# Self-attention value product and routed-expert scatter: finer semaphore waits

A Trainium2 kernel in raw Bass, reviewed for correctness before it was run.

## The reference

~~~python
import numpy as np
import jax
import jax.numpy as jnp
def _softmax(x, axis=-1):
    return jax.nn.softmax(x, axis=axis)
def _gelu(x):
    return jax.nn.gelu(x, approximate=True)
def _silu(x):
    return jax.nn.silu(x)
def _sigmoid(x):
    return jax.nn.sigmoid(x)
def _layernorm(x, axis=-1, eps=1e-05):
    m = jnp.mean(x, axis=axis, keepdims=True)
    v = jnp.var(x, axis=axis, keepdims=True)
    return (x - m) / jnp.sqrt(v + eps)
def _scatter_add(tgt, idx, src, axis=0):
    return tgt.at[idx].add(src)
def _segment_sum(src, seg, n):
    return jax.ops.segment_sum(src, seg, n)
kernel_name = 'mk_xattn_ffn_d1_seqx_r4_092552'
def setup_inputs(seed: int=0):
    np.random.seed(seed)
    _w = jnp.asarray
    def _rec_inputs():
        import jax
        import jax.numpy as jnp
        _rk = jax.random.key(seed)
        x = 7.22e-05 + 1 * jax.random.normal(jax.random.fold_in(_rk, 1), (4, 512, 512), jnp.float32)
        _lenS = 512 - jax.random.randint(jax.random.fold_in(_rk, 7), (4,), 0, max(1, 512 // 4) + 1, jnp.int32)
        _lenS2 = 512 - jax.random.randint(jax.random.fold_in(_rk, 8), (4,), 0, max(1, 512 // 4) + 1, jnp.int32)
        _ctx_1024P = jax.random.normal(jax.random.fold_in(_rk, 11), (4, 16, 256), jnp.float32)
        _ctx_1024c = jax.random.dirichlet(jax.random.fold_in(_rk, 511), 0.3 * jnp.ones((16,), jnp.float32), (4, 512))
        _ctx_1024t = jnp.einsum('bsk,bkd->bsd', _ctx_1024c, _ctx_1024P)
        _ctx_1024t = _ctx_1024t * jax.lax.rsqrt(jnp.mean(jnp.square(_ctx_1024t)) + 1e-12) * 0.953939
        ctx_1024 = 2.81802e-05 + 1.00001 * (_ctx_1024t + 0.3 * jax.random.normal(jax.random.fold_in(_rk, 611), (4, 512, 256), jnp.float32))
        return (x, ctx_1024)
    x, ctx_1024 = _rec_inputs()
    def _L0_xattn_setup():
        import jax, jax.numpy as jnp
        import numpy as np
        key = jax.random.key(seed)
        ks = jax.random.split(key, 6)
        B, L, N, C, D = (8, 128, 512, 256, 128)
        return {'teacher_logits': jax.random.normal(ks[0], (B, L, N), dtype=jnp.float32), 'teacher_features': jax.random.normal(ks[1], (B, N, C), dtype=jnp.float32), 'Wq': jax.random.normal(ks[2], (D, C), dtype=jnp.float32) * (1.0 / np.sqrt(C)), 'bq': jnp.zeros((D,), dtype=jnp.float32), 'Wk': jax.random.normal(ks[3], (D, C), dtype=jnp.float32) * (1.0 / np.sqrt(C)), 'bk': jnp.zeros((D,), dtype=jnp.float32)}
    _L0_xattn_all = _L0_xattn_setup()
    _L0_xattn_in = {k: v for k, v in _L0_xattn_all.items() if k in ('Wq', 'bq', 'Wk', 'bk')}
    del _L0_xattn_all
    def _L0_ffn_setup():
        import jax, jax.numpy as jnp
        import numpy as np
        B, S, D = (2, 512, 512)
        H, HD = (16, 128)
        E, K, I = (16, 6, 352)
        SI = 704
        EPS = 1e-06
        def rmsnorm(x, w):
            v = jnp.mean(jnp.square(x), axis=-1, keepdims=True)
            return x * jax.lax.rsqrt(v + EPS) * w
        key = jax.random.key(seed)
        ks = jax.random.split(key, 14)
        s = 0.02
        return {'hidden_states': jax.random.normal(ks[0], (B, S, D), jnp.float32), 'ln1_w': jnp.ones((D,), jnp.float32), 'ln2_w': jnp.ones((D,), jnp.float32), 'wq': jax.random.normal(ks[1], (D, H * HD), jnp.float32) * s, 'wk': jax.random.normal(ks[2], (D, H * HD), jnp.float32) * s, 'wv': jax.random.normal(ks[3], (D, H * HD), jnp.float32) * s, 'wo': jax.random.normal(ks[4], (H * HD, D), jnp.float32) * s, 'gate_w': jax.random.normal(ks[5], (E, D), jnp.float32) * s, 'eg_w': jax.random.normal(ks[6], (E, I, D), jnp.float32) * s, 'eu_w': jax.random.normal(ks[7], (E, I, D), jnp.float32) * s, 'ed_w': jax.random.normal(ks[8], (E, D, I), jnp.float32) * s, 'sg_w': jax.random.normal(ks[9], (SI, D), jnp.float32) * s, 'su_w': jax.random.normal(ks[10], (SI, D), jnp.float32) * s, 'sd_w': jax.random.normal(ks[11], (D, SI), jnp.float32) * s}
    _L0_ffn_all = _L0_ffn_setup()
    _L0_ffn_in = {k: v for k, v in _L0_ffn_all.items() if k in ('ln1_w', 'ln2_w', 'wq', 'wk', 'wv', 'wo', 'gate_w', 'eg_w', 'eu_w', 'ed_w', 'sg_w', 'su_w', 'sd_w')}
    del _L0_ffn_all
    return {'x': x, 'ctx_1024': ctx_1024, 'L0_xattn_Wq': _L0_xattn_in['Wq'], 'L0_xattn_bq': _L0_xattn_in['bq'], 'L0_xattn_Wk': _L0_xattn_in['Wk'], 'L0_xattn_bk': _L0_xattn_in['bk'], 'L0_ffn_ln1_w': _L0_ffn_in['ln1_w'], 'L0_ffn_ln2_w': _L0_ffn_in['ln2_w'], 'L0_ffn_wq': _L0_ffn_in['wq'], 'L0_ffn_wk': _L0_ffn_in['wk'], 'L0_ffn_wv': _L0_ffn_in['wv'], 'L0_ffn_wo': _L0_ffn_in['wo'], 'L0_ffn_gate_w': _L0_ffn_in['gate_w'], 'L0_ffn_eg_w': _L0_ffn_in['eg_w'], 'L0_ffn_eu_w': _L0_ffn_in['eu_w'], 'L0_ffn_ed_w': _L0_ffn_in['ed_w'], 'L0_ffn_sg_w': _L0_ffn_in['sg_w'], 'L0_ffn_su_w': _L0_ffn_in['su_w'], 'L0_ffn_sd_w': _L0_ffn_in['sd_w']}
def reference(x, ctx_1024, L0_xattn_Wq, L0_xattn_bq, L0_xattn_Wk, L0_xattn_bk, L0_ffn_ln1_w, L0_ffn_ln2_w, L0_ffn_wq, L0_ffn_wk, L0_ffn_wv, L0_ffn_wo, L0_ffn_gate_w, L0_ffn_eg_w, L0_ffn_eu_w, L0_ffn_ed_w, L0_ffn_sg_w, L0_ffn_su_w, L0_ffn_sd_w):
    import jax
    import jax.numpy as jnp
    def _L0_xattn_ref(teacher_logits, teacher_features, Wq, bq, Wk, bk):
        import jax, jax.numpy as jnp
        import numpy as np
        query = jnp.einsum('bnc,dc->bnd', teacher_features, Wq) + bq
        key = jnp.einsum('bnc,dc->bnd', teacher_features, Wk) + bk
        energy = jnp.einsum('bnd,bmd->bnm', query, key)
        attention = jax.nn.softmax(energy, axis=-1)
        x_m = jnp.einsum('bln,bmn->blm', teacher_logits, attention)
        return x_m
    def _L0_ffn_ref(hidden_states, ln1_w, ln2_w, wq, wk, wv, wo, gate_w, eg_w, eu_w, ed_w, sg_w, su_w, sd_w):
        import jax, jax.numpy as jnp
        import numpy as np
        B, S, D = (2, 512, 512)
        H, HD = (16, 128)
        E, K, I = (16, 6, 352)
        SI = 704
        EPS = 1e-06
        def rmsnorm(x, w):
            v = jnp.mean(jnp.square(x), axis=-1, keepdims=True)
            return x * jax.lax.rsqrt(v + EPS) * w
        b, s, d = hidden_states.shape
        x = hidden_states
        h = rmsnorm(x, ln1_w)
        q = (h @ wq).reshape(b, s, H, HD)
        k = (h @ wk).reshape(b, s, H, HD)
        v = (h @ wv).reshape(b, s, H, HD)
        scores = jnp.einsum('bqhd,bkhd->bhqk', q, k) / np.sqrt(HD).astype(np.float32)
        causal = jnp.tril(jnp.ones((s, s), bool))
        scores = jnp.where(causal, scores, jnp.float32(-1000000000.0))
        attn = jax.nn.softmax(scores, axis=-1)
        ao = jnp.einsum('bhqk,bkhd->bqhd', attn, v).reshape(b, s, H * HD) @ wo
        x = x + ao
        h = rmsnorm(x, ln2_w)
        t = h.reshape(-1, d)
        T = t.shape[0]
        logits = t @ gate_w.T
        probs = jax.nn.softmax(logits, axis=-1)
        topv, topi = jax.lax.top_k(probs, K)
        topv = topv / jnp.sum(topv, axis=-1, keepdims=True)
        cw = jnp.zeros((T, E), t.dtype).at[jnp.arange(T)[:, None], topi].add(topv)
        g = jnp.einsum('td,eid->eti', t, eg_w)
        u = jnp.einsum('td,eid->eti', t, eu_w)
        hh = jax.nn.silu(g) * u
        routed = jnp.einsum('eti,edi,te->td', hh, ed_w, cw)
        shared = jax.nn.silu(t @ sg_w.T) * (t @ su_w.T) @ sd_w.T
        out = x + (routed + shared).reshape(b, s, d)
        return out
    x = x + _L0_xattn_ref(_layernorm(x, axis=-1), ctx_1024, L0_xattn_Wq, L0_xattn_bq, L0_xattn_Wk, L0_xattn_bk)
    x = x + _L0_ffn_ref(_layernorm(x, axis=-1), L0_ffn_ln1_w, L0_ffn_ln2_w, L0_ffn_wq, L0_ffn_wk, L0_ffn_wv, L0_ffn_wo, L0_ffn_gate_w, L0_ffn_eg_w, L0_ffn_eu_w, L0_ffn_ed_w, L0_ffn_sg_w, L0_ffn_su_w, L0_ffn_sd_w)
    return x
_drawn_inputs = setup_inputs
def setup_inputs(seed=0):
    import zlib
    import numpy as np
    out = dict(_drawn_inputs(seed))
    spreads = {'L0_xattn_bq': (0.0, 0.1),
     'L0_xattn_bk': (0.0, 2.0),
     'L0_ffn_ln1_w': (1.0, 0.6),
     'L0_ffn_ln2_w': (1.0, 0.6)}
    factors = {'L0_ffn_wq': 8.0,
     'L0_ffn_wk': 8.0,
     'L0_ffn_gate_w': 8.0,
     'L0_ffn_eg_w': 6.943,
     'L0_ffn_eu_w': 6.789,
     'L0_ffn_ed_w': 6.789,
     'L0_ffn_sg_w': 8.0,
     'L0_ffn_su_w': 8.0,
     'L0_ffn_sd_w': 8.0}
    for name, (base, spread) in spreads.items():
        noise = np.random.default_rng([zlib.crc32(name.encode()), seed]).standard_normal(out[name].shape)
        drawn = base * np.exp(spread * noise) if base else spread * noise
        out[name] = jnp.asarray(drawn.astype(out[name].dtype))
    for name, factor in factors.items():
        out[name] = (out[name] * factor).astype(out[name].dtype)
    return out
~~~

## The kernel before

This version passed the check below.

Parts that the change does not touch are left out, as marked.

~~~python
from contextlib import ExitStack
import concourse.bass as bass
from concourse import mybir
F32 = mybir.dt.float32
F32R = mybir.dt.float32r
BF16 = mybir.dt.bfloat16
I32 = mybir.dt.int32
U32 = mybir.dt.uint32
ALU = mybir.AluOpType
ACT = mybir.ActivationFunctionType
AX = mybir.AxisListType
P = 128
NB = 4
S = 512
D = 512
DC = D // P
C = 256
CC = C // P
ST = S // P
T = NB * S
TT = T // P
H = 16
HD = 128
HP = H // 2
E = 16
TOPK = 6
I = 352
NSH = 2
NE = E + NSH
IT = [(0, 128), (128, 128), (256, 96)]
BT = 256
NBLOCKS = (T * TOPK + E * (BT - 1)) // BT // 2 * 2 + 2
SLOTS = NBLOCKS * BT
NEXP = NBLOCKS + 4
LN_EPS = 1e-5
RMS_EPS = 1e-6
MASKED = -1e30
ONE = 1
# ... lines 39 to 42 left out
def counting(sem):
# ... lines 44 to 47 left out
    return counters, count
def constants(nc, sem, ident, ident16, causal, neg_half, eps):
    made = sem("const_made")
    with nc.Block() as block:
        @block.gpsimd
        def _(pool):
            nc.gpsimd.memset(ident[:], 0.0).then_inc(made, 1)
            nc.gpsimd.memset(causal[:], 0.0).then_inc(made, 1)
            nc.gpsimd.memset(neg_half[:], -0.5).then_inc(made, 1)
# ... lines 57 to 63 left out
            pool.wait_ge(made, 7)
            nc.gpsimd.tensor_copy(ident16[:], ident[:]).then_inc(made, 1)
def cross_attention(nc, sem, ps, ident, neg_half, eps, HS, hT, x, ctxT, wqkT, bqk, ln1, spill):
    NU = 2
    n_of = lambda g, u: NU * g + u
    with ExitStack() as ctx:
        sb = lambda name, shape, dt=F32: ctx.enter_context(nc.sbuf_tensor(name, shape, dt))
        counters, count = counting(sem)
        X = [sb(f"x_{u}", [P, ST, S]) for u in range(NU)]
# ... lines 73 to 150 left out
        def _(pe):
# ... lines 152 to 156 left out
            with pe.Fori(0, NB // NU) as g:
                for u in range(NU):
# ... lines 159 to 167 left out
                    for i in range(ST):
                        pe.wait_ge(dve_xn, ONE + ST * n + i + 1)
                        pe.wait_ge(dve_t, ONE + tiles + max(i - 1, 0))
                        transposed(norm, i)
                    pe.wait_ge(dve_qk, ONE + 2 * n + 2)
# ... lines 173 to 177 left out
                    for i in range(ST):
                        pe.wait_ge(dve_nrm, ONE + ST * n + i + 1)
                        pe.wait_ge(dve_t, ONE + tiles + ST + i - 1)
                        transposed(prob, i)
                    pe.wait_ge(dve_t, ONE + tiles + 2 * ST)
                    pe.wait_ge(dve_x1, ONE + ST * n)
                    for i in range(ST):
# ... lines 185 to 190 left out
                    for i in range(ST):
                        pe.wait_ge(dve_h, ONE + ST * n + i + 1)
                        pe.wait_ge(dve_t, ONE + tiles + 2 * ST + i - 1)
                        transposed(norm, i)
        @block.scalar
        def _(act):
            act.wait_ge(ld_w, 48)
            nc.scalar.copy(w_s[0][:], w_raw[:]).then_inc(act_w, 1)
            with act.Fori(0, NB // NU) as g:
                for u in range(NU):
# ... lines 201 to 208 left out
                    for i in range(ST):
                        act.wait_ge(pe_t, ONE + tiles + i + 1)
                        nc.scalar.copy(xT[0][:, :, i * P:(i + 1) * P],
                                       ps[4 + i % 2][:].rearrange("p (j t) -> p j t", j=ST)).then_inc(act_t, 1)
                    for i in range(ST):
                        act.wait_ge(dve_max, ONE + ST * n + i + 1)
                        nc.scalar.activation(prob[:, i, :], ps[2 + i % 2][:], ACT.Exp, bias=negmax[:, i:i + 1],
                                             accum_out=rsum[:, i:i + 1]).then_inc(act_exp, 1)
                    for i in range(ST):
                        act.wait_ge(pe_t, ONE + tiles + ST + i + 1)
                        nc.scalar.copy(aT[0][:, :, i * P:(i + 1) * P],
                                       ps[4 + i % 2][:].rearrange("p (j t) -> p j t", j=ST)).then_inc(act_t, 1)
                    for i in range(ST):
                        act.wait_ge(pe_t, ONE + tiles + 2 * ST + i + 1)
                        nc.scalar.copy(hT[0][:, :, bass.ds((ST * n + i) * P, P)],
                                       ps[4 + i % 2][:].rearrange("p (j t) -> p j t", j=DC)).then_inc(act_t, 1)
        @block.vector
        def _(dve):
# ... lines 227 to 235 left out
            def low_of_tile(lo, hi, i, done):
                dve.wait_ge(act_t, ONE + done)
                nc.vector.tensor_tensor(lo, ps[4 + i % 2][:].rearrange("p (j t) -> p j t", j=ST),
                                        hi.bitcast(F32), ALU.subtract).then_inc(dve_t, 1)
            dve.wait_ge(ld_w, 48)
            dve.wait_ge(act_w, 1)
# ... lines 242 to 293 left out
def self_attention(nc, sem, ps, ident, ident16, causal, HS, hT, wqk, wv, wo):
    STEPS = 2 * NB
    VG = TT // 2
    with ExitStack() as ctx:
        sb = lambda name, shape, dt=F32: ctx.enter_context(nc.sbuf_tensor(name, shape, dt))
# ... lines 299 to 302 left out
        wo_s = [sb(f"wo_{s}", [P, 2, D], F32R) for s in ("hi", "lo")]
        v_s = [sb(f"v_{s}", [P, TT, 2 * HD], F32R) for s in ("hi", "lo")]
        qkT = [sb(f"qkT_{s}", [P, 2, S], F32R) for s in ("hi", "lo")]
        prob = sb("prob", [P, ST, S])
        pT = [sb(f"pT_{s}", [P, ST, S], F32R) for s in ("hi", "lo")]
        oT = [sb(f"oT_{s}", [P, S], F32R) for s in ("hi", "lo")]
        negmax = sb("negmax", [P, 2, ST])
# ... lines 310 to 314 left out
        TILES = list(reversed(range(ST)))
        ps_o = ps_t[0]
        SCALE = float(HD) ** -0.5
        width = [max(2, i + 1) * P for i in range(ST)]
        first = [0, P, 2 * P, 2 * P]
        ld_raw = [sem(f"ld_raw{r}") for r in range(2)]
        pool_hi, pool_lo, pool_0 = count("pool_hi"), count("pool_lo"), sem("pool_0")
        pe_qk, act_qk, dve_qk = count("pe_qk"), count("act_qk"), count("dve_qk")
        pe_v, act_v, dve_v = count("pe_v"), count("act_v"), count("dve_v")
        pe_s, dve_max, act_exp = count("pe_s"), count("dve_max"), count("act_exp")
        pe_t, act_t, dve_t = count("pe_t"), count("act_t"), count("dve_t")
        pe_o, act_o, dve_o = count("pe_o"), count("act_o"), count("dve_o")
        dve_ri, pe_w, dve_acc = count("dve_ri"), count("pe_w"), count("dve_acc")
        JOBS, EARLY = 4, 2
        flat_qk = [[w[:].rearrange("p a c n -> p (a c n)") for w in wqk_s[hh]] for hh in range(2)]
        flat_v = [w[:].rearrange("p c n -> p (c n)") for w in wv_s]
        flat_o = [w[:].rearrange("p a n -> p (a n)") for w in wo_s]
# ... lines 332 to 344 left out
        def _(pool):
            for counter in counters:
                nc.gpsimd.sem_inc(counter, ONE)
            for buf in oT + wo_s:
                nc.gpsimd.memset(buf[:].bitcast(F32), 0.0).then_inc(pool_0, 1)
            for buf in pT:
                nc.gpsimd.memset(buf[:].bitcast(F32), 0.0).then_inc(pool_0, 1)
            nc.gpsimd.memset(rinv[:], 0.0).then_inc(pool_0, 1)
# ... lines 353 to 362 left out
            with pool.Fori(0, HP) as g:
                for job in range(JOBS):
# ... lines 365 to 373 left out
                    split(job % 2, [flat_qk[1], flat_o, flat_qk[0], flat_v][job], EARLY + JOBS * g + job)
        @block.tensor
        def _(pe):
            def project(hh, b, m, c):
                last = matmul3(nc, ps_p[m][:], [w[:, m, c, :] for w in wqk_s[hh]],
                               [h[:, c, b * S:(b + 1) * S] for h in hT], c == 0, c == DC - 1)
                if c == DC - 1:
                    last.then_inc(pe_qk, 1)
            def output(s, i, n):
                hh = (s - 1) % STEPS // NB
                matmul3(nc, ps_w[i][:], [o[:, i * P:(i + 1) * P] for o in oT], [w[:, hh, :] for w in wo_s],
                        True, True).then_inc(pe_w, 1)
            pe.wait_ge(pool_0, 8)
# ... lines 387 to 390 left out
            with pe.Fori(0, HP) as g:
                pe.wait_ge(pool_lo, ONE + JOBS * g + 2)
                for v in range(VG):
# ... lines 394 to 397 left out
                    for k in range(2):
                        for c in range(DC):
                            last = matmul3(nc, ps_p[v % 2][:, k * 2 * HD:(k + 1) * 2 * HD],
                                           [h[:, c, (2 * v + k) * P:(2 * v + k + 1) * P] for h in hT],
                                           [w[:, c, :] for w in wv_s], c == 0, c == DC - 1)
                    last.then_inc(pe_v, 1)
                for s in range(STEPS):
                    hh, b = s // NB, s % NB
                    n = STEPS * g + s
                    nxt = ((s + 1) % STEPS // NB, (s + 1) % NB)
                    pe.wait_ge(dve_qk, ONE + 2 * n + 2)
                    for i in TILES:
                        if s == 0 and i == 1:
                            pe.wait_ge(dve_v, ONE + VG * g + VG)
                        matmul3(nc, ps_s[i][:, 0:width[i]], [q[:, 0, i * P:(i + 1) * P] for q in qkT],
                                [k[:, 1, 0:width[i]] for k in qkT], True, False)
                        nc.tensor.matmul(ps_s[i][:, i * P:(i + 1) * P], ident16[:], causal[:],
                                         start=False, stop=True).then_inc(pe_s, 1)
                    pe.wait_ge(dve_o, ONE + n)
                    if s == 1:
                        pe.wait_ge(pool_lo, ONE + JOBS * g + 4)
                    for i in range(ST):
                        output(s, i, n)
                    if s + 1 == NB:
                        pe.wait_ge(pool_lo, ONE + JOBS * g + 3)
                    elif s + 1 == STEPS:
                        pe.wait_ge(pool_lo, ONE + JOBS * g + 5)
                    pe.wait_ge(act_exp, ONE + ST * n + ST)
                    for c in range(DC):
                        project(*nxt, 0, c)
                    for k, i in enumerate(TILES):
                        if k < 2:
                            pe.wait_ge(dve_acc, ONE + ST * n + 3 + k)
                        else:
                            pe.wait_ge(dve_t, ONE + ST * n + k - 1)
                        for j in range(i + 1):
                            last = nc.tensor.transpose(ps_t[k % 2][:, j * P:(j + 1) * P], prob[:, i, j * P:(j + 1) * P], ident[:])
                        last.then_inc(pe_t, 1)
                        for c in [(), (0, 1), (2,), (3,)][k]:
                            project(*nxt, 1, c)
                    pe.wait_ge(dve_t, ONE + ST * n + ST)
                    for j in range(ST):
                        last = matmul3(nc, ps_o[:, first[j]:S],
                                       [v[:, b * ST + j, hh * HD:(hh + 1) * HD] for v in v_s],
                                       [p[:, j, first[j]:S] for p in pT], j == 0, j == ST - 1)
                    last.then_inc(pe_o, 1)
            pe.wait_ge(dve_o, ONE + STEPS * HP)
            for i in range(ST):
                output(0, i, STEPS * HP)
        @block.scalar
        def _(act):
            def high_qk(m, done):
                act.wait_ge(pe_qk, ONE + done)
                nc.scalar.mul(qkT[0][:, m, :], ps_p[m][:], SCALE if m == 0 else 1.0).then_inc(act_qk, 1)
            act.wait_ge(pool_0, 8)
            high_qk(0, 1)
            high_qk(1, 2)
            with act.Fori(0, HP) as g:
                for v in range(VG):
                    act.wait_ge(pe_v, ONE + VG * g + v + 1)
                    nc.scalar.copy(v_s[0][:, 2 * v:2 * v + 2, :],
                                   ps_p[v % 2][:].rearrange("p (k n) -> p k n", k=2)).then_inc(act_v, 1)
                for s in range(STEPS):
                    n = STEPS * g + s
                    for k, i in enumerate(TILES):
                        act.wait_ge(dve_max, ONE + ST * n + k + 1)
                        nc.scalar.activation(prob[:, i, 0:(i + 1) * P], ps_s[i][:, 0:(i + 1) * P], ACT.Exp,
                                             bias=negmax[:, s % 2, i:i + 1],
                                             accum_out=rsum[:, s % 2, i:i + 1]).then_inc(act_exp, 1)
                    high_qk(0, 2 * n + 3)
                    for k, i in enumerate(TILES):
                        act.wait_ge(pe_t, ONE + ST * n + k + 1)
                        nc.scalar.copy(pT[0][:, 0:i + 1, i * P:(i + 1) * P],
                                       ps_t[k % 2][:, 0:(i + 1) * P].rearrange("p (j t) -> p j t", t=P)).then_inc(act_t, 1)
                    high_qk(1, 2 * n + 4)
                    act.wait_ge(pe_o, ONE + n + 1)
                    nc.scalar.copy(oT[0][:], ps_o[:]).then_inc(act_o, 1)
        @block.vector
        def _(dve):
# ... lines 477 to 493 left out
            with dve.Fori(0, HP) as g:
                for v in range(VG):
                    dve.wait_ge(act_v, ONE + VG * g + v + 1)
                    nc.vector.tensor_tensor(v_s[1][:, 2 * v:2 * v + 2, :], ps_p[v % 2][:].rearrange("p (k n) -> p k n", k=2),
                                            v_s[0][:, 2 * v:2 * v + 2, :].bitcast(F32), ALU.subtract).then_inc(dve_v, 1)
                for s in range(STEPS):
                    n = STEPS * g + s
# ... lines 501 to 507 left out
                    for k, i in enumerate(TILES):
                        dve.wait_ge(act_t, ONE + ST * n + k + 1)
                        w = slice(i * P, (i + 1) * P)
                        nc.vector.tensor_tensor(pT[1][:, 0:i + 1, w], ps_t[k % 2][:, 0:(i + 1) * P].rearrange("p (j t) -> p j t", t=P),
                                                pT[0][:, 0:i + 1, w].bitcast(F32), ALU.subtract).then_inc(dve_t, 1)
                        if k == 1:
                            low_qk(0, 2 * n + 3)
                    low_qk(1, 2 * n + 4)
                    dve.wait_ge(act_o, ONE + n + 1)
                    nc.vector.tensor_tensor(oT[1][:], ps_o[:], oT[0][:].bitcast(F32), ALU.subtract).then_inc(dve_o, 1)
            add_output(0, STEPS * HP)
def normed_again(nc, sem, ps, ident, neg_half, eps, HS, hT, logits, rows, pad_rows, ln2, gateT, spill):
    NG = TT // ST
    with ExitStack() as ctx:
        sb = lambda name, shape, dt=F32: ctx.enter_context(nc.sbuf_tensor(name, shape, dt))
# ... lines 523 to 537 left out
        dve_st, dve_mv, pool_p, pool_r = count("dve_st3"), count("dve_mv3"), count("pool_p3"), count("pool_r3")
        dve_h, pe_t, act_t, dve_t = count("dve_h3"), count("pe_t3"), count("act_t3"), count("dve_t3")
        pool_a = count("pool_a")
        pe_l, act_l, pe_lt, act_lt = count("pe_l"), count("act_l"), count("pe_lt"), count("act_lt")
# ... lines 542 to 582 left out
        def _(pe):
            pe.wait_ge(dve_g, 1)
            with pe.Fori(0, NG // 2) as g2:
                for u in range(2):
                    g = 2 * g2 + u
                    for i in range(ST):
                        pe.wait_ge(dve_h, ONE + ST * g + i + 1)
                        pe.wait_ge(dve_t, ONE + ST * g + max(i - 1, 0))
                        for j in range(DC):
                            last = nc.tensor.transpose(ps[i % 2][:, j * P:(j + 1) * P], norm[u][:, i, j * P:(j + 1) * P], ident[:])
                        last.then_inc(pe_t, 1)
                    pe.wait_ge(dve_t, ONE + ST * g + ST)
                    pe.wait_ge(act_l, ONE + g)
                    for c in range(DC):
# ... lines 597 to 605 left out
        def _(act):
            act.wait_ge(ld_g, 32)
            nc.scalar.copy(gate_s[0][:], gate[:]).then_inc(act_g, 1)
            with act.Fori(0, NG) as g:
                for i in range(ST):
                    act.wait_ge(pe_t, ONE + ST * g + i + 1)
                    nc.scalar.copy(hT[0][:, :, bass.ds((ST * g + i) * P, P)],
                                   ps[i % 2][:].rearrange("p (j t) -> p j t", j=DC)).then_inc(act_t, 1)
                act.wait_ge(pe_l, ONE + g + 1)
                act.wait_ge(pe_lt, ONE + g)
# ... lines 616 to 620 left out
        def _(dve):
# ... lines 622 to 625 left out
            with dve.Fori(0, NG // 2) as g2:
                for u in range(2):
# ... lines 628 to 640 left out
                    for i in range(ST):
                        w = bass.ds((ST * g + i) * P, P)
                        dve.wait_ge(act_t, ONE + ST * g + i + 1)
                        nc.vector.tensor_tensor(hT[1][:, :, w], ps[i % 2][:].rearrange("p (j t) -> p j t", j=DC),
                                                hT[0][:, :, w].bitcast(F32), ALU.subtract).then_inc(dve_t, 1)
def shared_expert(nc, sem, ps, ident, HS, hT, logits, token_of, weight_of, expert_of, wgu, wdn, table, out, pad_out):
    NBLK = T // S
    STEPS = NSH * NBLK
    JOBS = 3
    NI = len(IT)
    with ExitStack() as ctx:
        sb = lambda name, shape, dt=F32: ctx.enter_context(nc.sbuf_tensor(name, shape, dt))
# ... lines 653 to 687 left out
        LOGITS, PICKED, PACKED = 1, 2, 3
# ... lines 689 to 711 left out
        def _(pool):
# ... lines 713 to 739 left out
            for t in range(TT):
                for r in range(TOPK):
                    i = t * TOPK + r
                    nc.gpsimd.indirect_dma_start(table, bass.IndirectOffsetOnAxis(ap=slot_i[:, i:i + 1], axis=0),
                                                 pair[:, t, r, :], None, bounds_check=SLOTS - 1,
                                                 oob_is_err=False).then_inc(scattered, 16)
        @block.tensor
        def _(pe):
# ... lines 748 to 760 left out
            for n in range(STEPS):
# ... lines 762 to 775 left out
                if n == 2:
# ... lines 777 to 779 left out
                    nc.tensor.matmul(ps_r[:, 0:TT * E], before[:], chosen, start=True, stop=True)
                    nc.tensor.matmul(ps_c[:, 0:TT * E], ones[:], chosen, start=True, stop=True).then_inc(pe_r, 1)
            down(STEPS - 1)
            pe.wait_ge(ld_t, 16)
            nc.tensor.transpose(ps_r[:, 0:P], fresh[:, :, 0], ident[:])
            nc.tensor.transpose(ps_c[:, 0:P], fresh[:, :, 1], ident[:]).then_inc(pe_tt, 1)
        @block.scalar
        def _(act):
            act.wait_ge(dve_r, LOGITS)
            nc.scalar.activation(ex[:], tmp[:], ACT.Exp).then_inc(act_e, 1)
            for n in range(STEPS):
# ... lines 791 to 794 left out
                for c, (_, w) in enumerate(IT):
# ... lines 796 to 800 left out
                    act.wait_ge(dve_p, q + 1)
                    nc.scalar.copy(hh[n % 2][0][0:w, c, :], prod[0:w, :]).then_inc(act_h, 1)
        @block.vector
        def _(dve):
# ... lines 805 to 877 left out
            for n in range(STEPS):
# ... lines 879 to 882 left out
                for c, (_, w) in enumerate(IT):
# ... lines 884 to 889 left out
                    dve.wait_ge(act_h, q + 1)
                    nc.vector.tensor_tensor(hh[n % 2][1][0:w, c, :], prod[0:w, :],
                                            hh[n % 2][0][0:w, c, :].bitcast(F32), ALU.subtract).then_inc(dve_h, 1)
                if n >= 1:
                    add_down(nc, dve, n - 1, HS, ps_d, pe_d, dve_acc, NBLK)
# ... lines 895 to 906 left out
    if n:
        dve.wait_ge(dve_acc, ST * n)
    for i in range(ST):
        t = n % NBLK * ST + i
        dve.wait_ge(pe_d, ST * n + i + 1)
        hs = HS[:, t * D:(t + 1) * D]
        nc.vector.tensor_tensor(hs, ps_d[i % 2][:], hs, ALU.add).then_inc(dve_acc, 1)
def routed_experts(nc, sem, ps, ident, token_of, weight_of, expert_of, rows, wgu, wdn, out):
    NI = len(IT)
    HALVES = BT // P
    GU, DN = 2 * DC * I, NI * D
    GUP, DNP = 4, NI
    PIECES = GUP + DNP
    assert HALVES == 2 and NBLOCKS % 2 == 0
    with ExitStack() as ctx:
        sb = lambda name, shape, dt=F32: ctx.enter_context(nc.sbuf_tensor(name, shape, dt))
        counters, count = counting(sem)
        gu_raw = [sb(f"gu_raw{q}", [P, GU]) for q in range(2)]
        dn_raw = [sb(f"dn_raw{q}", [P, DN]) for q in range(2)]
        gu_s = [[sb(f"gu_{q}{s}", [P, 2, DC, I], F32R) for s in ("hi", "lo")] for q in range(2)]
        dn_s = [[sb(f"dn_{q}{s}", [P, NI, D], F32R) for s in ("hi", "lo")] for q in range(2)]
        xg = [sb(f"xg{q}", [P, HALVES, D]) for q in range(2)]
        xT = [[sb(f"xT5_{q}{s}", [P, DC, BT], F32R) for s in ("hi", "lo")] for q in range(2)]
        hh = [[sb(f"hh5_{q}{s}", [P, NI, BT], F32R) for s in ("hi", "lo")] for q in range(2)]
        silu = [sb(f"silu5_{k}", [P, BT]) for k in range(2)]
        prod = [sb(f"prod5_{k}", [P, BT]) for k in range(2)]
        y = [sb(f"y{q}", [P, HALVES, D]) for q in range(2)]
        gidx = [[sb(f"gidx{q}{h}", [P, 1], U32) for h in range(HALVES)] for q in range(2)]
        sidx = [[sb(f"sidx{q}{h}", [P, 1], U32) for h in range(HALVES)] for q in range(2)]
        carry = sb("carry5", [P, 1])
        begin = sb("begin", [P, 1])
        FIRST = 16
        ps_g, ps_u, ps_t, ps_d = ps[0:2], ps[2:4], ps[4:6], ps[6:8]
        ld_gu, ld_dn, ld_x = ([sem(f"{k}{q}") for q in range(2)] for k in ("ld_gu", "ld_dn", "ld_xg"))
        added, pool_c = sem("added"), count("pool_c5")
        pool_0 = sem("pool_05")
        act_w, dve_w, act_x, dve_x, pe_x = (count(k) for k in ("act_w5", "dve_w5", "act_x", "dve_x", "pe_x"))
        pe_g, pe_u, act_s, dve_p, act_h, dve_h = (count(k) for k in ("pe_g5", "pe_u5", "act_s5", "dve_p5", "act_h5", "dve_h5"))
        pe_d, dve_y, dve_i = count("pe_d5"), count("dve_y"), count("dve_i")
        block = ctx.enter_context(nc.Block())
        def gu_piece(buf, k):
            return buf.rearrange("p m c i -> p (m c i)")[:, k * GU // GUP:(k + 1) * GU // GUP]
        @block.sync
        def _(sp):
            def expert(n):
                return sp.value_load(expert_of[0:1, n], min_val=0, max_val=E - 1)
            def load(buf, src, e, landed):
                sp.dma_start(buf[:], src[bass.ds(e, 1)].rearrange("a p n -> p (a n)")).then_inc(landed, 16)
            load(gu_raw[0], wgu, expert(slice(0, 1)), ld_gu[0])
            with sp.Fori(0, NBLOCKS // 2) as g:
                for q in range(2):
                    n = 2 * g + q
                    this, following = expert(bass.ds(n, 1)), expert(bass.ds(n + 1, 1))
                    sp.wait_ge(dve_w, ONE + PIECES * n)
                    load(dn_raw[q], wdn, this, ld_dn[q])
                    load(gu_raw[1 - q], wgu, following, ld_gu[1 - q])
            sp.wait_ge(ld_gu[0], 16 * (NBLOCKS // 2 + 1))
        @block.gpsimd
        def _(pool):
            def gather(q):
                for h in range(HALVES):
                    nc.gpsimd.indirect_dma_start(xg[q][:, h, :], None, rows, bass.IndirectOffsetOnAxis(ap=gidx[q][h][:], axis=0),
                                                 bounds_check=T + BT - 1, oob_is_err=True).then_inc(ld_x[q], 16)
            def scatter(q):
                for h in range(HALVES):
                    nc.gpsimd.indirect_dma_start(out, bass.IndirectOffsetOnAxis(ap=sidx[q][h][:], axis=0), y[q][:, h, :], None,
                                                 bounds_check=T + BT - 1, oob_is_err=True,
                                                 compute_op=ALU.add).then_inc(added, 16)
            def take_waits(done):
                pool.wait_ge(pool_c, ONE + done)
                nc.gpsimd.tensor_tensor(carry[:], ident[:, 0:1], ident[:, 0:1], ALU.add).then_inc(pool_c, 1)
            for counter in counters:
                nc.gpsimd.sem_inc(counter, ONE)
            for buf in [y[0], carry] + [b for b in dn_s[1] + hh[1]]:
                nc.gpsimd.memset(buf[:].bitcast(F32), 0.0).then_inc(pool_0, 1)
            pool.wait_ge(pool_0, 6)
            pool.wait_ge(dve_i, ONE + 1)
            nc.gpsimd.dma_start(begin[:], ident[:, 0:1]).then_inc(added, FIRST)
            pool.wait_ge(added, FIRST)
            gather(0)
            gather(1)
            with pool.Fori(0, NBLOCKS // 2) as g:
                for q in range(2):
                    n = 2 * g + q
                    pool.wait_ge(dve_i, ONE + n + 2)
                    pool.wait_ge(pe_x, ONE + HALVES * (n + 1))
                    take_waits(2 * n)
                    gather(q)
                    pool.wait_ge(dve_y, ONE + HALVES * n)
                    pool.wait_ge(added, FIRST + 16 * HALVES * n)
                    take_waits(2 * n + 1)
                    scatter(q)
            pool.wait_ge(dve_i, ONE + NBLOCKS + 2)
            pool.wait_ge(dve_y, ONE + HALVES * NBLOCKS)
            pool.wait_ge(added, FIRST + 16 * HALVES * NBLOCKS)
            scatter(0)
            pool.wait_ge(added, FIRST + 16 * HALVES * (NBLOCKS + 1))
            for q in range(2):
                pool.wait_ge(ld_x[q], 16 * HALVES * (NBLOCKS // 2 + 1))
        @block.tensor
        def _(pe):
            def transposed(q):
                for h in range(HALVES):
                    for j in range(DC):
                        last = nc.tensor.transpose(ps_t[h][:, j * P:(j + 1) * P], xg[q][:, h, j * P:(j + 1) * P], ident[:])
                    last.then_inc(pe_x, 1)
            pe.wait_ge(pool_0, 6)
            pe.wait_ge(ld_x[0], 16 * HALVES)
            transposed(0)
            with pe.Fori(0, NBLOCKS // 2) as g:
                for q in range(2):
# ... lines 1018 to 1032 left out
                    for h in range(HALVES):
                        for c, (_, w) in enumerate(IT):
                            last = matmul3(nc, ps_d[h][:], [x[0:w, c, h * P:(h + 1) * P] for x in hh[1 - q]],
                                           [x[0:w, c, :] for x in dn_s[1 - q]], c == 0, c == NI - 1)
                        last.then_inc(pe_d, 1)
        @block.scalar
        def _(act):
# ... lines 1040 to 1052 left out
            with act.Fori(0, NBLOCKS // 2) as g:
                for q in range(2):
# ... lines 1055 to 1060 left out
                    def high_product(c):
                        k, w = (NI * q + c) % 2, IT[c][1]
                        act.wait_ge(dve_p, ONE + NI * n + c + 1)
                        nc.scalar.copy(hh[q][0][0:w, c, :], prod[k][0:w, :]).then_inc(act_h, 1)
                    act.wait_ge(ld_dn[q], 16 * (g + 1))
                    act.wait_ge(pe_d, ONE + HALVES * n)
# ... lines 1067 to 1084 left out
        def _(dve):
# ... lines 1086 to 1093 left out
                                        gu_piece(gu_s[q][0][:], k).bitcast(F32), ALU.subtract).then_inc(dve_w, 1)
            def low_dn(q, c, done):
                dve.wait_ge(act_w, ONE + done)
                nc.vector.tensor_tensor(dn_s[q][1][:, c, :], dn_raw[q][:, c * D:(c + 1) * D],
                                        dn_s[q][0][:, c, :].bitcast(F32), ALU.subtract).then_inc(dve_w, 1)
            for q in range(2):
                for h in range(HALVES):
                    at = HALVES * (q + 2) + h
                    last = nc.vector.tensor_copy(gidx[q][h][:], token_of[:, at:at + 1])
            last.then_inc(dve_i, 1)
            dve.wait_ge(pool_0, 6)
            for k in range(GUP):
                low_gu(0, k, k + 1)
            for h in range(HALVES):
                low_rows(0, -1, h)
            with dve.Fori(0, NBLOCKS // 2) as g:
                for q in range(2):
                    n = 2 * g + q
                    split = GUP + PIECES * n
                    def product(c):
                        k, w = (NI * q + c) % 2, IT[c][1]
                        dve.wait_ge(act_s, ONE + NI * n + c + 1)
                        dve.wait_ge(pe_u, ONE + NI * n + c + 1)
                        dve.wait_ge(dve_h, ONE + NI * n + max(c - 1, 0))
                        nc.vector.tensor_tensor(prod[k][0:w, :], ps_u[k][0:w, 0:BT], silu[k][0:w, :], ALU.mult).then_inc(dve_p, 1)
                    def low_product(c):
                        k, w = (NI * q + c) % 2, IT[c][1]
                        dve.wait_ge(act_h, ONE + NI * n + c + 1)
                        nc.vector.tensor_tensor(hh[q][1][0:w, c, :], prod[k][0:w, :], hh[q][0][0:w, c, :].bitcast(F32),
                                                ALU.subtract).then_inc(dve_h, 1)
                    dve.wait_ge(added, FIRST + 16 * HALVES * n)
                    for h in range(HALVES):
                        nc.vector.tensor_copy(sidx[q][h][:], token_of[:, bass.ds(HALVES * n + h, 1)])
                    for h in range(HALVES):
                        last = nc.vector.tensor_copy(gidx[q][h][:], token_of[:, bass.ds(HALVES * (n + 4) + h, 1)])
                    last.then_inc(dve_i, 1)
                    low_dn(q, 0, split + 1)
                    low_dn(q, 1, split + 2)
                    low_gu(1 - q, 0, split + 3)
                    product(0)
                    low_dn(q, 2, split + 4)
                    low_product(0)
                    low_gu(1 - q, 1, split + 5)
                    product(1)
                    low_gu(1 - q, 2, split + 6)
                    low_product(1)
                    product(2)
                    low_rows(1 - q, n, 0)
                    low_product(2)
                    low_rows(1 - q, n, 1)
                    low_gu(1 - q, 3, split + 7)
                    for h in range(HALVES):
                        dve.wait_ge(pe_d, ONE + HALVES * n + h + 1)
                        nc.vector.tensor_scalar(y[1 - q][:, h, :], ps_d[h][:], weight_of[:, bass.ds(HALVES * n + h, 1)], None,
                                                ALU.mult).then_inc(dve_y, 1)
            dve.wait_ge(added, FIRST + 16 * HALVES * NBLOCKS)
            for h in range(HALVES):
                last = nc.vector.tensor_copy(sidx[0][h][:], token_of[:, HALVES * NBLOCKS + h:HALVES * NBLOCKS + h + 1])
            last.then_inc(dve_i, 1)
def program(nc, x, ctxT, wqkT, bqk, ln1, ln2, wqk, wv, wo, gateT, wgu, wdn, out):
    with ExitStack() as ctx:
        sb = lambda name, shape, dt=F32: ctx.enter_context(nc.sbuf_tensor(name, shape, dt))
        sem = lambda name: ctx.enter_context(nc.semaphore(name))
        spill = nc.dram_tensor("x1_spill", [NB, P, ST, D], F32, kind="Internal").ap()
        rows = nc.dram_tensor("normed_rows", [T + BT, D], F32, kind="Internal").ap()
        table = nc.dram_tensor("slot_table", [SLOTS, 2], F32, kind="Internal").ap()
        tiled = lambda a: a[0:T, :].rearrange("(b t p) n -> b p t n", p=P, b=NB)
        pads = lambda a: [a[T + k * P:T + (k + 1) * P, :] for k in range(BT // P)]
        ident = sb("ident", [P, P])
        ident16 = sb("ident16", [P, P], BF16)
        causal = sb("causal", [P, P], BF16)
        neg_half = sb("neg_half", [P, ST])
        eps = sb("eps", [P, 2, ST])
        ps = [ctx.enter_context(nc.psum_tensor(f"ps{k}", [P, 512], F32)) for k in range(8)]
        constants(nc, sem, ident, ident16, causal, neg_half, eps)
        token_of = sb("token_of", [P, SLOTS // P + 8], U32)
        weight_of = sb("weight_of", [P, SLOTS // P + 2])
        expert_of = sb("expert_of", [1, NEXP], I32)
        with ExitStack() as stream:
            HS = stream.enter_context(nc.sbuf_tensor("HS", [P, TT * D], F32))
            hT = [stream.enter_context(nc.sbuf_tensor(f"hT_{s}", [P, DC, T], F32R)) for s in ("hi", "lo")]
            cross_attention(nc, sem, ps, ident, neg_half, eps, HS, hT, x, ctxT, wqkT, bqk, ln1, spill)
            self_attention(nc, sem, ps, ident, ident16, causal, HS, hT, wqk, wv, wo)
            logits = stream.enter_context(nc.sbuf_tensor("logits", [P, TT, E], F32))
            normed_again(nc, sem, ps, ident, neg_half, eps, HS, hT, logits, tiled(rows), pads(rows), ln2, gateT, spill)
            shared_expert(nc, sem, ps, ident, HS, hT, logits, token_of, weight_of, expert_of, wgu[E:NE], wdn[E:NE],
                          table, tiled(out), pads(out))
        routed_experts(nc, sem, ps, ident, token_of, weight_of, expert_of, rows, wgu, wdn, out)
def kernel(**inputs):
    import numpy as np
# ... lines 1184 to 1191 left out
    gu = np.stack([experts_of("eg_w", "sg_w"), experts_of("eu_w", "su_w")], axis=1)
    qk = np.stack([w("wq").reshape(DC, P, H, HD), w("wk").reshape(DC, P, H, HD)])
    cycled = lambda m: np.concatenate([m, m[0:1]])
    arrays = {
# ... lines 1196 to 1200 left out
        "ln2": w("ln2_w"),
        "wqk": cycled(qk.transpose(3, 2, 0, 1, 4).reshape(H, P, 2 * DC * HD)),
        "wv": cycled(w("wv").reshape(DC, P, HP, 2 * HD).transpose(2, 1, 0, 3).reshape(HP, P, DC * 2 * HD)),
        "wo": w("wo").reshape(HP, 2, P, D).transpose(0, 2, 1, 3).reshape(HP, P, 2 * D),
        "gateT": chunks(w("gate_w").T),
        "wgu": gu.transpose(0, 1, 3, 2).reshape(NE, 2, DC, P, I).transpose(0, 3, 1, 2, 4).reshape(NE, P, 2 * DC * I),
        "wdn": down.reshape(NE, len(IT), P, D).transpose(0, 2, 1, 3).reshape(NE, P, len(IT) * D),
    }
    nc = bacc.Bacc("TRN2", target_bir_lowering=False, num_devices=1)
    arrays = {"in_" + k: np.ascontiguousarray(v) for k, v in arrays.items()}
    args = [nc.dram_tensor(k, v.shape, mybir.dt.from_np(v.dtype), kind="ExternalInput").ap() for k, v in arrays.items()]
    out = nc.dram_tensor("out", (T + BT, D), F32, kind="ExternalOutput").ap()
# ... lines 1213 to 1216 left out
~~~

## The change

The change lets two engines start sooner. In self-attention, the first two matmuls of the product of values and probabilities, which use only the high halves of the transposed probabilities, no longer wait for the Vector engine's last subtraction; the matmuls after them do. In the routed experts, the Vector engine no longer waits for the previous block's scatter before it refills the scatter indices, but only for the scatter two blocks back, which used the same index buffer. Three small start-up DMAs raise the base of `added` to 48, so the first, lower wait value stays positive.

~~~diff
--- before.py
+++ after.py
@@ -434,13 +434,19 @@
                             last = nc.tensor.transpose(ps_t[k % 2][:, j * P:(j + 1) * P], prob[:, i, j * P:(j + 1) * P], ident[:])
                         last.then_inc(pe_t, 1)
                         for c in [(), (0, 1), (2,), (3,)][k]:
                             project(*nxt, 1, c)
-                    pe.wait_ge(dve_t, ONE + ST * n + ST)
+                    pe.wait_ge(act_t, ONE + ST * n + ST)
                     for j in range(ST):
-                        last = matmul3(nc, ps_o[:, first[j]:S],
-                                       [v[:, b * ST + j, hh * HD:(hh + 1) * HD] for v in v_s],
-                                       [p[:, j, first[j]:S] for p in pT], j == 0, j == ST - 1)
+                        o, (v_hi, v_lo) = ps_o[:, first[j]:S], [v[:, b * ST + j, hh * HD:(hh + 1) * HD] for v in v_s]
+                        p_hi, p_lo = [p[:, j, first[j]:S] for p in pT]
+                        if j == 0:
+                            pe.wait_ge(dve_t, ONE + ST * n + ST - 1)
+                        nc.tensor.matmul(o, v_hi, p_hi, start=j == 0, stop=False)
+                        nc.tensor.matmul(o, v_lo, p_hi, start=False, stop=False)
+                        if j == 0:
+                            pe.wait_ge(dve_t, ONE + ST * n + ST)
+                        last = nc.tensor.matmul(o, v_hi, p_lo, start=False, stop=j == ST - 1)
                     last.then_inc(pe_o, 1)
             pe.wait_ge(dve_o, ONE + STEPS * HP)
             for i in range(ST):
                 output(0, i, STEPS * HP)
@@ -933,10 +939,11 @@
         y = [sb(f"y{q}", [P, HALVES, D]) for q in range(2)]
         gidx = [[sb(f"gidx{q}{h}", [P, 1], U32) for h in range(HALVES)] for q in range(2)]
         sidx = [[sb(f"sidx{q}{h}", [P, 1], U32) for h in range(HALVES)] for q in range(2)]
         carry = sb("carry5", [P, 1])
-        begin = sb("begin", [P, 1])
-        FIRST = 16
+        STARTS = 3
+        begin = sb("begin", [P, STARTS])
+        FIRST = 16 * STARTS
         ps_g, ps_u, ps_t, ps_d = ps[0:2], ps[2:4], ps[4:6], ps[6:8]
         ld_gu, ld_dn, ld_x = ([sem(f"{k}{q}") for q in range(2)] for k in ("ld_gu", "ld_dn", "ld_xg"))
         added, pool_c = sem("added"), count("pool_c5")
         pool_0 = sem("pool_05")
@@ -980,9 +987,10 @@
             for buf in [y[0], carry] + [b for b in dn_s[1] + hh[1]]:
                 nc.gpsimd.memset(buf[:].bitcast(F32), 0.0).then_inc(pool_0, 1)
             pool.wait_ge(pool_0, 6)
             pool.wait_ge(dve_i, ONE + 1)
-            nc.gpsimd.dma_start(begin[:], ident[:, 0:1]).then_inc(added, FIRST)
+            for k in range(STARTS):
+                nc.gpsimd.dma_start(begin[:, k:k + 1], ident[:, 0:1]).then_inc(added, 16)
             pool.wait_ge(added, FIRST)
             gather(0)
             gather(1)
             with pool.Fori(0, NBLOCKS // 2) as g:
@@ -1120,9 +1128,9 @@
                         k, w = (NI * q + c) % 2, IT[c][1]
                         dve.wait_ge(act_h, ONE + NI * n + c + 1)
                         nc.vector.tensor_tensor(hh[q][1][0:w, c, :], prod[k][0:w, :], hh[q][0][0:w, c, :].bitcast(F32),
                                                 ALU.subtract).then_inc(dve_h, 1)
-                    dve.wait_ge(added, FIRST + 16 * HALVES * n)
+                    dve.wait_ge(added, FIRST + 16 * HALVES * (n - 1))
                     for h in range(HALVES):
                         nc.vector.tensor_copy(sidx[q][h][:], token_of[:, bass.ds(HALVES * n + h, 1)])
                     for h in range(HALVES):
                         last = nc.vector.tensor_copy(gidx[q][h][:], token_of[:, bass.ds(HALVES * (n + 4) + h, 1)])
~~~

## The check

The check is the build for the chip, then a run in the instruction-level simulator with its race detector on. The run must end, and the outputs must be finite and agree with the reference within bounds. The ways it can end:

A. it passes
B. a data race: two accesses to the same memory (SBUF, PSUM or DRAM) that nothing orders, a PSUM bank conflict among them
C. a semaphore race: a wait that different increments can meet, or an increment or clear that is not ordered with a wait and can change what the wait sees
D. deadlock or hang: instructions wait on each other for ever, whether the build finds the cycle, the simulator stops, or the run times out
E. NaN or inf turns up in an output or on the way
F. wrong values: finite, but they differ from the reference by more than the check allows
G. a read of memory that was never written or still holds another tile's data, or an access out of bounds
H. the build refuses the kernel: no space, an operand or instruction that the hardware rules do not allow, or a check of the builder such as low-precision accumulation
I. the chip stops the program with an error

## The review, before the run

**Self-attention, bank of `ps_o`.** `ps_o = ps_t[0]`, and `TILES` runs 3, 2, 1, 0, so k=2 is the last tile to use `ps_t[0]` and k=3 uses `ps_t[1]`. The first matmul follows `pe.wait_ge(act_t, ONE + ST * n + ST)` and `pe.wait_ge(dve_t, ONE + ST * n + ST - 1)`. ScalarE has then read all four tiles and VectorE has read k=0..2. VectorE may still read k=3, but in the other bank. Safe.

**Self-attention, `pT`.** The two early matmuls of j=0 read only `pT[0]`, complete at `act_t` 4n+4. VectorE's k=3 subtraction writes `pT[1][:, 0:1, 0:P]`, which only j=0 reads. The third matmul comes after `dve_t` reaches 4n+4. Later j follow in program order. The next step overwrites `pT` only after that step's `pe_t`, which PE raises after these matmuls. Safe.

**Self-attention, accumulation and counters.** `start` is set only on the first j=0 matmul, which covers all 512 columns; `stop` is set on the last. The three products are hi·hi, lo·hi and hi·lo, as a split product needs. `act_t` and `dve_t` each have one producing engine after initialisation, which `pool_0` orders. No cycle: neither producer needs `pe_o` of this step to reach its fourth count.

**Start-up DMAs.** Three DMAs write distinct columns of `begin` and each adds 16. Pool waits for the full 48. At n=0 VectorE waits for 48 − 32 = 16, a partial count of three unordered DMAs. Before the loop, however, VectorE runs `low_rows(0, -1, h)`. That needs block 0's transposes, which need `ld_x[0]`, whose gather is issued after Pool saw 48. All three increments precede the wait, so it should be harmless.

**Waits on `added` for n ≥ 1.** Call the scatter of Pool trip n sc(n). Pool issues sc(n−1) only after `added` reaches 48 + 32(n−1), so those increments cannot help meet VectorE's new wait at that value. The wait proves sc(0) to sc(n−2) complete.

**`sidx[q]`.** Its last reader before trip n is sc(n−2). The new wait is exactly enough. `gidx[q]` is protected by the completed gather of block n, through the transposes.

**`y[1 - q]`: the place that deserves the least trust.** At the end of trip n, VectorE writes `nc.vector.tensor_scalar(y[1 - q][:, h, :], ...)`. The last reader of that buffer is sc(n−1), since trip n−1 had the opposite q and ran `scatter(q)`. The old wait, 32n above the base, proved sc(n−1) complete and so protected `y` as well as `sidx`. The new wait proves only sc(n−2).

With numbers: sc(0) reads `y[0]` and raises `added` from 48 to 80. Trip n=1 writes `y[0]`. Its wait was for FIRST + 32 (80 on the new base) and is now 48, which holds before sc(0) is even issued.

Other paths that might order the two:
- The write waits on `pe_d` for trip n. The rows transposed in PE's trip n are block n+1, whose gather Pool issues in trip n−1 before sc(n−1). Even FIFO completion of the queue would not cover the scatter.
- Pool waits for sc(n−1) in trip n, after its gather of block n+2. The next work it releases is sc(n) and the gather of block n+3, which this write does not need.
- `dve_y` orders the write before the later scatter, not after the earlier one.
- `pool_c` is waited on only by Pool in the code shown.
- Weight loads depend on `dve_w`, not on `added`.

Nothing visible orders the scatter's read of `y` before VectorE's rewrite. The scatter probably finishes well before that rewrite, so values would likely be right, but a happens-before detector should report the pair. The hidden PE and ScalarE lines have no evident reason to wait on `added`.

**Build and space.** `begin` grows by two fp32 columns; shapes and dtypes match. Safe.

Chances: A 13%, B 76%, C 7%, D 1%, E 0.5%, F 1%, G 0.5%, H 0.5%, I 0.5%.

Forecast: B

## The result

The version failed with a data race.

~~~text
RaceCondition: Single-core race (core 0)
WRITE(y0) without proper synchronization with prior op READ(y0) that updates added to 64, but this WRITE only waited on added >= 48. The prior op is SDMA packets on SWDGE queue 0 (qPoolDynamic) engines 0,1,2,3,4,5,6,7,8,9,10,11,12,13,14,15 (#105 on engine 0).
Prior Instruction I-6180 :  PL DMACopy out=[dt.float32@out_set:[[512, 2304], [1, 512]]] in=[dt.float32@y0_set:[[1024, 128], [1, 512]], dt.uint32@sidx00_set:[[1, 128], [1, 1]], R[Pool_val_2303_6178]] queue=qPoolDynamic mode=Copy oob_is_err=True cce_op=AluOpType.add single_packet=False ant_dge_precooked=False  update:S[added]+=16
Current Instruction I-6889 : DVE TensorScalarPtr out=[dt.float32@y0_set:[[1024, 128], [1, 512]]] in=[dt.float32@ps6_set:[[512, 128], [1, 512]], dt.float32@weight_of_set:R[DVE_tmp_6890][[130, 128], [1, 1]]] op0=AluOpType.mult reverse0=False op1=AluOpType.bypass reverse1=False apply_transpose=False is_tensor_scalar_addr=False is_scalar_tensor_tensor=False is_tensor_tensor_scan=False negate_second_output=False  update:S[dve_y]++1
~~~

## The repair

A later version passed the same check. Against the failing version:

~~~diff
--- before.py
+++ after.py
@@ -1144,18 +1144,19 @@
                     low_gu(1 - q, 1, split + 5)
                     product(1)
                     low_gu(1 - q, 2, split + 6)
                     low_product(1)
                     product(2)
                     low_rows(1 - q, n, 0)
                     low_product(2)
                     low_rows(1 - q, n, 1)
                     low_gu(1 - q, 3, split + 7)
+                    dve.wait_ge(added, FIRST + 16 * HALVES * n)
                     for h in range(HALVES):
                         dve.wait_ge(pe_d, ONE + HALVES * n + h + 1)
                         nc.vector.tensor_scalar(y[1 - q][:, h, :], ps_d[h][:], weight_of[:, bass.ds(HALVES * n + h, 1)], None,
                                                 ALU.mult).then_inc(dve_y, 1)
             dve.wait_ge(added, FIRST + 16 * HALVES * NBLOCKS)
             for h in range(HALVES):
                 last = nc.vector.tensor_copy(sidx[0][h][:], token_of[:, HALVES * NBLOCKS + h:HALVES * NBLOCKS + h + 1])
             last.then_inc(dve_i, 1)
 def program(nc, x, ctxT, wqkT, bqk, ln1, ln2, wqk, wv, wo, gateT, wgu, wdn, out):
~~~

## Why

The fault lies in one changed line in the VectorE loop of `routed_experts`: `dve.wait_ge(added, FIRST + 16 * HALVES * (n - 1))`. The old wait, `FIRST + 16 * HALVES * n`, stood before the refill of `sidx[q]`, but it guarded two buffers. It proved that the scatter of Pool trip n−1 had finished. That scatter reads `sidx[1 - q]` and `y[1 - q]`, and VectorE writes `y[1 - q]` at the end of trip n. For `sidx[q]`, last read by the scatter of trip n−2, the old wait was one trip stricter than needed. For `y[1 - q]` it was exactly enough, and no other line shown took its place.

The message can be counted out:

- `STARTS = 3` makes `FIRST` 48. Pool sees 48 before it issues any gather or scatter.
- In trip n=0 (q=0), `scatter(0)` reads `y[0]` with `sidx[0][0]`, then with `sidx[0][1]`. The two halves raise `added` to 64 and then to 80. The reported prior op uses `sidx00` and "updates added to 64", so it is the first half of that scatter.
- VectorE waits for 48 − 32 = 16 in trip 0 and for 48 + 0 = 48 in trip 1. Trip 1 has q=1, so its `tensor_scalar` writes `y[0]`. The reported write reads `ps6`, which is `ps_d[0]`, so h=0.
- 48 is the value before any scatter has completed. Hence "this WRITE only waited on added >= 48".

Before the change, the wait in trip 1 was also 48, but on a base of 16: 16 + 32, with both halves of the first scatter done. After the change the same number proves nothing about that scatter.

The other waits before the write do not help. `pe_d` of trip 1 leads back to the gather of block 2, which Pool issues in trip 0 before that trip's scatter. `dve_y` orders VectorE's writes before later scatters, which is the opposite direction.

The repair adds `dve.wait_ge(added, FIRST + 16 * HALVES * n)` just before the writes of `y[1 - q]`. In trip 1 this is 80, reached only when both halves of the first scatter have completed. In general it proves the scatters of trips 0 to n−1 complete, because Pool itself waits for the earlier total before each scatter. This is a real cure: the write now comes after the read it must follow.

It adds no cycle. From VectorE, the scatter of trip n−1 needs `dve_i` from VectorE's trip n−1 and `dve_y` from trips up to n−2, all raised before this wait.

The early wait with `(n - 1)` stays in the repaired version, as do the three start-up DMAs and the self-attention change. That version passed, so the check finds no fault in them once `y` has its own wait; the lowered wait did harm only through the cover it took from `y[1 - q]`. Restoring the old wait at the top of the trip should also order the pair, but would undo the early refill of `sidx` (not run).

The failing run stopped at this report, so it does not show whether any value came out wrong.

## On a chip

It could do harm on a chip: a scatter still reading `y` while VectorE rewrites it could add a later block's rows at an earlier block's token indices, giving finite wrong values and no error. The Trainium skill's page "DMA: Bandwidth & Descriptors" gives the DMA's completion semaphore as the ordering a kernel author has, and the code no longer waited for it before the rewrite. How often the timing would let it happen is not shown; when Pool keeps pace, most of a block's work or more stands between the scatter and the write, but no wait enforces that.

## The review in hindsight

The review was right in letter and cause. The step that decided it was to ask what else the weakened wait had protected, instead of checking only the `sidx[q]` written next to it. For `sidx[q]` it found the new wait "exactly enough". It then went on to `y[1 - q]`, noted that "trip n−1 had the opposite q and ran `scatter(q)`", and so found the last reader one trip too recent for the new wait.

Its numbers match the message: a wait of 48 in trip 1 against a scatter that takes `added` from 48 towards 80. It also closed the other routes, `pe_d`, `dve_y` and the Pool's own wait, before it called the pair unordered.

Its doubt about the partial count of 16 in trip 0 was settled by code order before the loop. The repaired version keeps that wait and passed. The remark that values "would likely be right" is a timing estimate that no run shown confirms or refutes.

## What to carry to other kernels

When a semaphore wait is lowered or moved, list every buffer the awaited instruction reads or writes, and every later access the old wait covered, not only the one beside it. Two buffers read by the same DMA can be refilled at different distances: here `sidx[q]` two trips after its last reader, `y[1 - q]` only one. Give each refill its own wait, placed just before it, and work out the value for the first trips; when the base moves as well, the same number can prove something else.
